# A change to a kernel

A Trainium2 kernel in raw Bass. Each change is traced through the code before it is run; then its result is given, and at the end why.

## The kernel

This version passes the check below. Parts that the changes do not touch are left out, as marked.

~~~python
from contextlib import ExitStack
import numpy as np
import concourse.bass as bass
from concourse import mybir
F32 = mybir.dt.float32
F32R = mybir.dt.float32r
U32 = mybir.dt.uint32
ALU = mybir.AluOpType
ACT = mybir.ActivationFunctionType
AX = mybir.AxisListType.X
P = 128
HEADS = 16
HD = P // HEADS
E = 8
LN_X, LN_ATTN, LN_X1, LN_H = range(4)
LNS = 4
DVE_STEPS = 72
LAG_S2 = 16 + 8
LAG_PV = 12
EXP_RING = 4
SHIFT = 18
Y_AT = LAG_S2 + LAG_PV + 17
P_AT, PROJ_AT, LN2_AT, T2_AT, LOGITS_AT, ROUTE_AT, COUNT_AT = 2, 5, 10, 18, 20, 22, 29
# ... lines 24 to 33 stand in the diff
    def __init__(self, steps):
        self.steps, self.at = steps, 0
    def go_on(self, slot):
        while self.at <= slot:
            self.at = next(self.steps, END)
def is_row(row, n):
    return isinstance(row, int) and row == n
EPS = 1e-5
HG = 4
HJ = HEADS // HG
QR = 32
TILES = 32
REGION = (TILES + 1) * P
SLOT_TILES = TILES + E
RING = 8
Z, RESIDUAL, GATE, TOKEN = slice(0, P), slice(P, 2 * P), slice(2 * P, 3 * P), slice(3 * P, 3 * P + 1)
# ... lines 50 to 88 left out
def build(nc, a, out, scratch, slots):
    B, S, D = a["x"].shape
    NT = S // P
# ... lines 92 to 95 left out
    assert D == P and S == 512 and HT == 4 and NT == 4 and B * NT == TILES and SLOT_TILES % RING == 0
    with ExitStack() as ctx:
# ... lines 98 to 111 left out
        rep_w = sb("rep_w", [P, 2, HG, HJ, 4, HD])
# ... lines 113 to 117 left out
        cT = sb("cT", [P, B])
        cth = sb("cth", [P, B])
        mod_bc = sb("mod_bc", [P, 3, P])
        all_mod_cols = sb("all_mod_cols", [P, B, 2])
# ... lines 122 to 132 left out
        tanh_gateT = sb("tanh_gateT", [P, S])
        silu_qk = sb("silu_qk", [P, NT, 2 * P])
        after_silu = silu_qk[:, :, :].rearrange("p t n -> p (t n)").rearrange("p (r n) -> p r n", r=2)
        attnT = after_silu[:, 0]
# ... lines 137 to 156 left out
        mod, modt = (spare[0:B, n * 6 * P:(n + 1) * 6 * P] for n in range(2))
        x1 = sb("x1", [P, NT, P])
        vones = sb("vones", [P, NT, HEADS, QR])
        rounded = sb("rounded", [P, 2, S], F32R)
        kq_parts = sb("kq_parts", [P, 2 * HG, S], F32R)
# ... lines 162 to 206 left out
        bank = ctx.enter_context(nc.psum_tensor("bank", [P, 8, S], F32))
# ... lines 208 to 230 left out
        gate_ready = sem("gate_ready")
# ... lines 232 to 236 left out
        qT_ready = sem("qT_ready")
        kT_ready = sem("kT_ready")
# ... lines 239 to 242 left out
        attn_mm = sem("attn_mm")
        gated = sem("gated")
# ... lines 245 to 250 left out
        rounded_ready = sem("rounded_ready")
        parts_ready = sem("parts_ready")
        quads_ready = sem("quads_ready")
        max_mm = sem("max_mm")
# ... lines 255 to 264 left out
        y_ready = sem("y_ready")
# ... lines 266 to 288 left out
        w_loaded = sem("w_loaded")
        z_landed = [sem(f"z_landed{r}") for r in range(RING)]
        z_mm = sem("z_mm")
        zT_done = sem("zT_done")
        w1_copied = sem("w1_copied")
        up_mm = sem("up_mm")
        gelu_done = sem("gelu_done")
        down_mm = sem("down_mm")
        y_scaled = sem("y_scaled")
        y_done = sem("y_done")
        out_stored = [sem(f"out_stored{r}") for r in range(RING)]
        N_LOADS = 12
# ... lines 301 to 306 stand in the diff
        def _(sp):
            def load(dst, src):
                sp.dma_start(dst, src).then_inc(loaded, 16)
            sp.dma_start(cT[:, :], a["cT"]).then_inc(c_loaded, 16)
            sp.dma_start(wmod, a["wmod"]).then_inc(c_loaded, 16)
            def load_x(row):
                sp.dma_start(x[:, :, :], a["x"][bass.ds(row, 1)].rearrange("a (t p) d -> p (a t) d", p=P))\
                    .then_inc(x_landed, 16)
            def mod_rows(row, first, count):
                return scratch[bass.ds(row, 1), first * P:(first + count) * P]
            def load_mod(row):
                sp.dma_start(mod_bc[:, :, :], mod_rows(row, GA, 3).rearrange("a (m d) -> a m d", d=P)
# ... lines 319 to 365 left out
            with sp.Fori(1, B - 2) as i:
                softmax_row(i, True, True)
            softmax_row(B - 2, True, False)
            softmax_row(B - 1, True, False)
            sp.wait_ge(yT_ready, HG * B)
# ... lines 371 to 375 left out
            for e in range(E):
                at = sp.value_load(pads_at[0:1, e:e + 1], min_val=0, max_val=E * REGION)
                sp.dma_start(slots[bass.ds(at, P), :], pads).then_inc(padded, 16)
# ... lines 379 to 381 left out
            def load_z(n, r):
                at = sp.value_load(tile_at[0:1, bass.ds(n, 1)], min_val=0, max_val=E * REGION)
                sp.dma_start(z_in[:, r, :], slots[bass.ds(at, P), :]).then_inc(z_landed[r], 16)
# ... lines 385 to 393 left out
        def _(pool):
# ... lines 395 to 398 left out
            def pause(k, n):
                pool.wait_ge(paused[k], n + 1)
                nc.gpsimd.tensor_tensor(pauses[:, k:k + 1], minus_half[:, 0:1], minus_half[:, 1:2], ALU.mult)                    .then_inc(paused[k], 1)
# ... lines 402 to 404 left out
            def query_blocks(row, c):
                if c < 2:
                    pool.wait_ge(qT_ready, row + 1)
                else:
                    pool.wait_ge(unit_mm, row * UNITS + 5 * (c - 1))
                nc.gpsimd.tensor_tensor(q_blocks[:, c % 2], qT[:, c * P:(c + 1) * P].unsqueeze(1)
                                        .broadcast_to([P, HEADS, P]),
                                        const("head_mask").unsqueeze(2).broadcast_to([P, HEADS, P]), ALU.mult)\
                    .then_inc(blocks_ready, 1)
            def modulate(row):
                pool.wait_ge(norm_ready, row * LNS + LN_X1 + 1)
                pool.wait_ge(mod_landed, 32 * row + 32)
                if not is_row(row, 0):
                    pool.wait_ge(carried, 2 * row)
                nc.gpsimd.tensor_tensor(h[:, :, :], norm[:, :, :],
                                        mod_bc[:, CB - GA, :].unsqueeze(1).broadcast_to([P, NT, P]), ALU.mult)\
                    .then_inc(pool_step, 1)
                pool.wait_ge(pool_step, row + 1)
                nc.gpsimd.tensor_tensor(h[:, :, :], h[:, :, :],
                                        mod_bc[:, SB - GA, :].unsqueeze(1).broadcast_to([P, NT, P]), ALU.add)\
                    .then_inc(h_ready, 1)
            def query_quads(row, g):
                pool.wait_ge(parts_ready, row * 2 * HG + 2 * g + 2)
                nc.gpsimd.tensor_tensor(q_quads[:, g], kq_parts[:, 2 * g + 1, :].bitcast(F32).unsqueeze(1)
                                        .broadcast_to([P, HJ, S]),
                                        const("quad_mask").unsqueeze(2).broadcast_to([P, HJ, S]), ALU.mult)\
                    .then_inc(quads_ready, 1)
            def cross(row):
# ... lines 433 to 437 left out
                for d0, d1 in ((0, hd2), (hd2, 0)):
                    nc.gpsimd.tensor_tensor(crosses[:, :, :, d0:d0 + hd2], heads[:, :, :, d1:d1 + hd2],
                                            sin[:, :, :, d0:d0 + hd2].broadcast_to([P, NT, 2 * HEADS, hd2]), ALU.mult)\
                        .then_inc(crossed, 1)
            def finish(row):
                pool.wait_ge(norm2_ready, row + 1)
                pool.wait_ge(gb_landed, 16 * row + 16)
                nc.gpsimd.tensor_tensor(rows[:, :, RESIDUAL], h_kept[:, :, :], rows[:, :, GATE], ALU.mult)\
                    .then_inc(kept_step, 1)
                pool.wait_ge(kept_step, row + 1)
                nc.gpsimd.tensor_tensor(rows[:, :, RESIDUAL], rows[:, :, RESIDUAL], x1_kept[:, :, :], ALU.add)\
# ... lines 449 to 456 left out
            def softmax_row(before, after, ahead):
                if after is not None:
                    query_blocks(after, 2)
                if before is not None:
                    rsqrt(var2_ready, rstd2_ready, before + 1)
                if after is not None:
                    query_blocks(after, 3)
                if before is not None:
                    finish(before)
                if after is not None:
                    rsqrt(var_ready, rstd_ready, after * LNS + LN_ATTN + 1)
                if before is not None:
                    scatter(before)
                if after is not None:
                    rsqrt(var_ready, rstd_ready, after * LNS + LN_X1 + 1)
                    modulate(after)
                    rsqrt(var_ready, rstd_ready, after * LNS + LN_H + 1)
                if ahead is not None:
                    rsqrt(var_ready, rstd_ready, ahead * LNS + LN_X + 1)
                if after is not None:
                    query_quads(after, 0)
                    query_quads(after, 1)
                if ahead is not None:
                    cross(ahead)
                if after is not None:
# ... lines 482 to 491 stand in the diff
            query_blocks(0, 0)
            query_blocks(0, 1)
            softmax_row(None, 0, 1)
            softmax_row(None, 1, 2)
            with pool.Fori(1, B - 2) as i:
                softmax_row(i - 1, i + 1, i + 2)
            softmax_row(B - 3, B - 1, None)
            softmax_row(B - 2, None, None)
            softmax_row(B - 1, None, None)
            pool.wait_ge(y_transposed, HG * B)
            nc.gpsimd.memset(pads, 0.0).then_inc(pads_ready, 1)
            pool.wait_ge(pads_ready, 1)
            nc.gpsimd.memset(pads[:, TOKEN].bitcast(U32), B * S).then_inc(pads_ready, 1)
            def scatter_out(n, r):
                pool.wait_ge(y_done, n + 1)
                pause(1, n)
                pool.indirect_dma_start(out_rows, bass.IndirectOffsetOnAxis(ap=z_in[:, r, TOKEN].bitcast(U32), axis=0),
                                        y_tile[:, r % 4, :], None, bounds_check=B * S - 1, oob_is_err=False)\
# ... lines 510 to 514 left out
        def _(act):
# ... lines 516 to 518 left out
            def copy_T(row, n, dst, b, w, bias):
                act.wait_ge(transposed, row * 3 + n + 1)
                nc.scalar.activation(dst[:, :], bank[:, b, :], ACT.Identity, scale=w, bias=bias).then_inc(hT_ready, 1)
            def inputs(row):
                yield T_X_AT + 1
                act.wait_ge(mod_landed, 32 * row + 32)
                copy_T(row, 0, pT, 0, mod_cols[:, 1:2], mod_cols[:, 0:1])
                for t in range(NT):
                    yield QKV_AT[t] + 1
                    act.wait_ge(qkv_mm, row * NT + t + 1)
                    nc.scalar.activation(tanh_qk[:, t, :], bank[:, t % 2, 0:2 * P], ACT.Tanh, scale=0.5)
                    nc.scalar.activation(v[:, t, :], bank[:, t % 2, 2 * P:3 * P], ACT.Identity)
                    nc.scalar.activation(v_heads[:, t].rearrange("p q (j n) -> p q j n", j=HJ)[:, :, :, 0:HD], bank[:, t % 2, 2 * P:3 * P].rearrange(
                        "p (q j d) -> p q j d", q=HG, d=HD), ACT.Identity).then_inc(tanh_ready, 1)
                yield GATE_AT + 1
                act.wait_ge(gate_mm, row + 1)
                nc.scalar.activation(tanh_gateT[:, :], bank[:, 0, :], ACT.Tanh, scale=0.5).then_inc(gate_ready, 1)
                yield T_QK_AT + 1
                act.wait_ge(q_transposed, row + 1)
                nc.scalar.activation(qT[:, :], bank[:, 0, :], ACT.Identity).then_inc(qT_ready, 1)
                yield T_QK_AT + 2
                act.wait_ge(k_transposed, row + 1)
                nc.scalar.activation(kT[:, :], bank[:, 1, :], ACT.Identity).then_inc(kT_ready, 1)
            def linear(row):
                yield T_ATTN_AT + 1
                copy_T(row, 1, pT, 7, ln_cols[:, 0:1], ln_cols[:, 1:2])
                yield T_H_AT + 1
                copy_T(row, 2, hT, 7, ln_cols[:, 2:3], ln_cols[:, 3:4])
            def keys(row):
                for r in range(2 * HG):
                    yield KEY_AT[r] + 1
                    act.wait_ge(qkproj_mm, row * 2 * HG + r + 1)
# ... lines 551 to 557 stand in the diff
                act.wait_ge(vproj_mm, row + 1)
                nc.scalar.activation(vones[:, :, :, 0:HD],
                                     bank[:, 4, :].rearrange("p (t h d) -> p t h d", h=HEADS, d=HD),
                                     ACT.Identity).then_inc(vones_ready, 1)
            def finish(row):
                yield P_AT + 1
                act.wait_ge(p_transposed, row * 2 + 1)
                nc.scalar.activation(pT[:, :], bank[:, 4, :], ACT.Identity).then_inc(pT_ready, 1)
                yield T2_AT + 1
                act.wait_ge(p_transposed, row * 2 + 2)
                nc.scalar.activation(pT[:, :], bank[:, 4, :], ACT.Identity, scale=ln_cols[:, 4:5],
                                     bias=ln_cols[:, 5:6]).then_inc(pT_ready, 1)
            def carry(row, has_before):
# ... lines 571 to 573 left out
                nc.scalar.activation(h_kept[:, :, :], h[:, :, :], ACT.Identity).then_inc(carried, 1)
                yield CARRY_AT + 2
                nc.scalar.activation(x1_kept[:, :, :], x1[:, :, :], ACT.Identity).then_inc(carried, 1)
            def softmax_row(i, *stages):
                stages = [Stage(steps) for steps in stages]
                for s in range(SLOTS):
                    for stage in stages:
                        stage.go_on(s)
                    if i is None:
                        continue
                    if s % 16 == SHIFT % 16 and SHIFT <= s < SHIFT + 16 * HG:
# ... lines 585 to 588 left out
                        nc.scalar.activation(shiftT[:, g % 2, :], bank[0:2 * HJ, 5, :], ACT.Identity)\
# ... lines 590 to 598 left out
                    if m >= 27 and m % 16 == 11:
                        g = (m - 27) // 16
                        act.wait_ge(pv_mm, i * HG * NT + NT * (g + 1))
                        nc.scalar.activation(yT[:, g, :], bank[:, 4, :], ACT.Identity).then_inc(yT_ready, 1)
# ... lines 603 to 605 left out
            softmax_row(None, linear(0), inputs(1), keys(0))
            softmax_row(0, values(0), carry(0, False), linear(1), inputs(2), keys(1))
            with act.Fori(1, B - 2) as i:
                softmax_row(i, finish(i - 1), values(i), carry(i, True), linear(i + 1), inputs(i + 2), keys(i + 1))
            softmax_row(B - 2, finish(B - 3), values(B - 2), carry(B - 2, True), linear(B - 1), keys(B - 1))
            softmax_row(B - 1, finish(B - 2), values(B - 1), carry(B - 1, True))
            softmax_row(None, finish(B - 1))
            def copy_z(n, r):
                act.wait_ge(z_mm, n + 1)
                nc.scalar.activation(zT[:, r % 2, :], bank[:, r % 2, 0:P], ACT.Identity, scale=ln_cols[:, 4:5],
# ... lines 616 to 630 left out
        def _(pe):
            mm = nc.tensor.matmul
            pe.wait_ge(silu_c, 2)
            mm(bank[0:B, 0, :], cth[:, :], wmod[:, 0:S], start=True, stop=True)
            for n in range(2):
                mm(bank[:, 3, n * B:(n + 1) * B], wmod[:, n * P:(n + 1) * P], cth[:, :], start=True, stop=True)
            mm(bank[0:B, 1, 0:2 * P], cth[:, :], wmod[:, S:6 * P], start=True, stop=True).then_inc(mod_mm, 1)
            pe.wait_ge(loaded, 16 * N_LOADS)
            mm(bank[:, 2, 0:P], gate1_wT[:, :], gate2_w[:, :], start=True, stop=True).then_inc(gate_w_mm, 1)
            pe.wait_ge(prepared, PREPARED)
            def tile(T, t):
                return T[:, t * P:(t + 1) * P]
            def transpose_tiles(b, src, signal):
# ... lines 644 to 655 stand in the diff
                    if n == 0:
                        pe.wait_ge(blocks_ready, row * NT + c + 1)
                    q = max(n - 1, 0)
                    last = mm(bank[:, 6 + u % 2, :].rearrange("p (h n) -> p h n", n=P), tile(kT, c),
                              q_blocks[:, c % 2].rearrange("p (q j) n -> p j q n", j=4)[:, q], start=True, stop=True)
                last.then_inc(unit_mm, 1)
# ... lines 662 to 670 stand in the diff
                pe.wait_ge(unit_taken, row * UNITS + min(5 * (c + 1), UNITS))
                if c >= 1:
                    mm(bank[:, 5, 0:P], state[:, c - 1, :], tile(qT, c), start=True, stop=False,
                       skip_group_check=True)
                for n in range(4):
                    for q in range(HG):
                        last = mm(bank[QR * q:QR * (q + 1), 5, 0:P], v_heads[:, c, q, QR * n:QR * (n + 1)],
# ... lines 678 to 683 stand in the diff
                if core is not None:
                    pe.wait_ge(max_taken, core * NQ + NQ)
                elif row:
                    pe.wait_ge(kT_ready, row)
                transpose_tiles(0, lambda t: norm[:, t, :], transposed)
                for t in range(NT):
                    yield QKV_AT[t]
                    if t == 0:
                        pe.wait_ge(hT_ready, row * 3 + 1)
                    if t >= 2:
                        pe.wait_ge(silu_ready, row * NT + t - 1)
                    mm(bank[:, t % 2, 0:3 * P], tile(pT, t), attn_w[:, 0:3 * P], start=True, stop=True)\
                        .then_inc(qkv_mm, 1)
                yield GATE_AT
                pe.wait_ge(silu_ready, row * NT + NT - 1)
                mm(bank[:, 0, :], attn_w[:, 3 * P:4 * P], pT[:, :], start=True, stop=True).then_inc(gate_mm, 1)
                yield T_QK_AT
                pe.wait_ge(rot_ready, row + 1)
                pe.wait_ge(gate_ready, row + 1)
# ... lines 703 to 718 stand in the diff
                yield T_ATTN_AT
                pe.wait_ge(norm_ready, row * LNS + LN_ATTN + 1)
                transpose_tiles(7, lambda t: norm[:, t, :], transposed)
                yield OUT_AT
                pe.wait_ge(hT_ready, row * 3 + 2)
                for t in range(NT):
                    last = mm(tile(bank[:, 6, :], t), tile(pT, t), attn_wo[:, :], start=True, stop=True)
                last.then_inc(out_mm, 1)
# ... lines 727 to 740 stand in the diff
                pe.wait_ge(hT_ready, row * 3 + 3)
                if has_before:
                    pe.wait_ge(x2_ready, row)
                for t in range(NT):
                    last = mm(tile(bank[:, 4, :], t), tile(hT, t), msa_w[:, 2 * P:3 * P], start=True, stop=True)
                last.then_inc(vproj_mm, 1)
            def transpose_y(row, g, b):
                pe.wait_ge(yT_ready, row * HG + g + 1)
                for t in range(NT):
                    last = nc.tensor.transpose(tile(bank[:, b, :], t), tile(yT[:, g], t), ident)
                last.then_inc(y_transposed, 1)
            def outputs(row):
                for g in range(HG - 1):
                    yield Y_AT + 16 * g
                    pe.wait_ge(shiftT_ready, row * HG + min(g + 3, HG))
                    if g >= 1:
                        pe.wait_ge(y_ready, row * HG + g)
                    transpose_y(row, g, 5)
            def finish(row, has_next):
# ... lines 760 to 762 left out
                pe.wait_ge(y_ready, row * HG + HG)
# ... lines 764 to 766 left out
                for t in range(NT):
                    last = mm(tile(bank[:, 4, :], t), tile(pT, t), proj_w[:, :], start=True, stop=True)
# ... lines 769 to 771 left out
                if has_next:
                    pe.wait_ge(vones_ready, row + 2)
                transpose_tiles(4, lambda t: rows[:, t, Z], p_transposed)
                yield LOGITS_AT
                pe.wait_ge(pT_ready, row * 2 + 2)
                for t in range(NT):
                    last = mm(bank[:, 4, t * E:(t + 1) * E], tile(pT, t), router_w[:, :], start=True, stop=True)
                last.then_inc(logits_mm, 1)
                yield COUNT_AT
                pe.wait_ge(routed, row + 1)
                flat = onehot[:, :, :].rearrange("p t e -> p (t e)")
                mm(bank[:, 4, P:P + NT * E], const("causal"), flat, start=True, stop=True)
# ... lines 784 to 797 stand in the diff
                pe.wait_ge(shift_ready, i * HG + g + 1)
# ... lines 799 to 805 stand in the diff
                    last = mm(tile(bank[0:2 * HJ, 5, :], t), shift[:, g, t].rearrange("p j s -> p (j s)"),
                              ident_r[:, :], start=True, stop=True)
                last.then_inc(shift_mm, 1)
            def shifted_scores(i, m):
                g, t, j = m // (NT * HJ), m // HJ % NT, m % HJ
                if m % 16 == 0:
                    pe.wait_ge(shift_landed[g % 2], i * 16 * HJ * 2 + 16 * HJ * (g // 2 + 1))
                if m >= 2:
                    pe.wait_ge(exp_ready, i * NQ + m - 1)
                mm(bank[:, 2 + m % 2, :], tile(k_part(g), t), q_quads[:, g, j],
                   start=True, stop=True).then_inc(s2_mm, 1)
            def weighted_values(i, n, has_before):
# ... lines 818 to 825 left out
                        if has_before:
                            pe.wait_ge(counts_taken, i)
                last = mm(bank[QR * j:QR * (j + 1), 4, :], vones[:, t, HJ * g + j, :],
                          exps[:, w % EXP_RING, j, :], start=t == 0, stop=t == NT - 1)
                if j == HJ - 1:
                    last.then_inc(pv_mm, 1)
            def softmax_row(i, has_before, has_next, *stages):
                stages = [Stage(steps) for steps in stages]
                for s in range(SLOTS):
                    for stage in stages:
                        stage.go_on(s)
# ... lines 837 to 843 stand in the diff
                        shifted_scores(i, s - LAG_S2)
                    if 0 <= s - LAG_S2 - LAG_PV:
                        weighted_values(i, s - LAG_S2 - LAG_PV, has_before)
                for stage in stages:
                    stage.go_on(END - 1)
            softmax_row(None, False, True, inputs(0, None))
            softmax_row(None, False, True, linear(0, None), inputs(1, None), keys(0))
            softmax_row(0, False, True, values(0, False), linear(1, 0), outputs(0), inputs(2, 0), keys(1))
            with pe.Fori(1, B - 2) as i:
# ... lines 853 to 859 stand in the diff
                k, r = k + r // RING, r % RING
                pe.wait_ge(z_landed[r], 16 * (k + 1))
                nc.tensor.transpose(bank[:, r % 2, 0:P], z_in[:, r, Z], ident).then_inc(z_mm, 1)
            def expert_of(n):
                return pe.value_load(expert[0:1, bass.ds(n, 1)], min_val=0, max_val=E - 1)
            def up(n, r, is_first):
                pe.wait_ge(w1_copied, n + 1)
                pe.wait_ge(zT_done, n + 1)
                if not is_first:
                    pe.wait_ge(gelu_done, n - 1)
                for t in range(HT):
                    last = mm(tile(bank[:, 2 + r % 2, :], t), tile(w1_tile[:, r % 2], t), zT[:, r % 2, :],
                              start=True, stop=True)
                last.then_inc(up_mm, 1)
            def down(n, r, is_first):
# ... lines 875 to 878 left out
                for t in range(HT):
                    last = mm(bank[:, 6 + r % 2, 0:P], tile(geluT[:, r % 2], t),
# ... lines 881 to 903 left out
        def _(dve):
            V = nc.vector
            dve.wait_ge(silu_c, 1)
            V.scalar_tensor_tensor(cth[:, :], cth[:, :], 1.0, cT[:, :], ALU.add, ALU.mult).then_inc(silu_c, 1)
            V.memset(rep_w[:, :, :, :, :, :].rearrange("p a b c d e -> p (a b c d e)"), 0.0).then_inc(prepared, 1)
# ... lines 909 to 913 left out
            V.tensor_scalar(mod[:, 0:S], bank[0:B, 0, :], 0.5, None, ALU.mult).then_inc(mod_step, 1)
            V.tensor_scalar(mod[:, S:6 * P], bank[0:B, 1, 0:2 * P], 0.5, None, ALU.mult).then_inc(mod_step, 1)
            dve.wait_ge(mod_step, 2)
            for n, m in enumerate((1, 4)):
                V.tensor_scalar(mod[:, m * P:(m + 1) * P], mod[:, m * P:(m + 1) * P], 1.0, None, ALU.add)\
                    .then_inc(mod_step, 1)
            for n, m in enumerate((2, 5)):
                V.tensor_scalar(modt[:, m * P:(m + 1) * P], mod[:, m * P:(m + 1) * P], 0.0, 2.0, ALU.is_ge,
                                ALU.mult).then_inc(mod_step, 1)
            for n, m in enumerate((2, 5)):
                gate = mod[:, m * P:(m + 1) * P]
                dve.wait_ge(mod_step, 6 + 3 * n)
                V.scalar_tensor_tensor(gate, gate, -1.0, gate, ALU.mult, ALU.max).then_inc(mod_step, 1)
# ... lines 927 to 929 left out
                V.scalar_tensor_tensor(gate, modt[:, m * P:(m + 1) * P], -1.0, gate, ALU.add, ALU.mult)\
                    .then_inc(mod_step, 1)
            V.tensor_scalar(all_mod_cols[:, :, 0], bank[:, 3, 0:B], 0.5, None, ALU.mult).then_inc(mod_step, 1)
            V.tensor_scalar(all_mod_cols[:, :, 1], bank[:, 3, B:2 * B], 0.5, 1.0, ALU.mult, ALU.add)\
# ... lines 934 to 939 left out
            for part in range(2):
                for g in range(HG):
                    src = msa_w[:, part * P + g * QR:part * P + (g + 1) * QR].rearrange("p (j d) -> p j d", d=HD)
                    V.tensor_copy(rep_w[:, part, g, :, 0:3, :], src.unsqueeze(2).broadcast_to([P, HJ, 3, HD]))\
# ... lines 944 to 952 left out
            def variances(at, src, eps, signal):
                for t in range(NT):
                    if t == 2:
                        yield at + 1
                    step(V.bn_stats(stats[:, t, :], src[:, t, :]))
                yield at + 2
# ... lines 959 to 961 left out
                step(V.tensor_tensor(mean, mean_e, mean_o, ALU.add))
                step(V.tensor_tensor(diff, mean_e, mean_o, ALU.subtract))
                step(V.tensor_tensor(var, var_e, var_o, ALU.add))
                settle()
                step(V.tensor_scalar(mean, mean, 0.5, None, ALU.mult))
                step(V.tensor_tensor(diff, diff, diff, ALU.mult))
                step(V.tensor_scalar(var, var, 1.0 / P, eps, ALU.mult, ALU.add))
                settle()
                V.scalar_tensor_tensor(vareps[:, :], diff, 0.25, var, ALU.mult, ALU.add).then_inc(signal, 1)
            def normalize(at, src, rstd_signal, count, signal, dst=norm):
                dve.wait_ge(rstd_signal, count)
                for t in range(NT):
                    if t == 2:
                        yield at + 1
                    last = V.tensor_scalar(dst[:, t, 0:P], src[:, t, :], moments[:, 0, t:t + 1], rstd[:, t:t + 1],
                                           ALU.subtract, ALU.mult)
                last.then_inc(signal, 1)
            def layer_norm(row, n, src, eps, free, count):
                at = (LN_X_AT, LN_ATTN_AT, LN_X1_AT, LN_H_AT)[n]
                yield from variances(at, src, eps, var_ready)
                at += LN_SLOTS
                yield at
                if free is not None:
                    dve.wait_ge(free, count)
                yield from normalize(at, src, rstd_ready, row * LNS + n + 1, norm_ready)
            def tiles(b):
                return bank[:, b, :].rearrange("p (t n) -> p t n", n=P)
            def take_unit(row, c, n):
                u = 5 * c + (n if c < NT - 1 or n == 0 else n - 1)
                dve.wait_ge(unit_mm, row * UNITS + u + 1)
                if n == 1:
                    V.tensor_tensor(state[:, c, :], bank[:, 6 + u % 2, 0:P], const("blockdiag"), ALU.mult)\
                        .then_inc(unit_taken, 1)
                    if c >= 1:
                        dve.wait_ge(unit_taken, row * UNITS + u + 1)
                        V.tensor_tensor(state[:, c, :], state[:, c, :], state[:, c - 1, :], ALU.add)\
                            .then_inc(state_ready, 1)
                    return
                if n == 0 and c >= 1:
                    dve.wait_ge(attn_mm, row * NT + c)
                V.tensor_tensor(scores_m[:, max(n - 1, 0)],
# ... lines 1003 to 1008 stand in the diff
                yield from layer_norm(row, LN_X, x, EPS, *((None, 0) if is_row(row, 0) else (transposed, 3 * row)))
                for t in range(NT):
                    yield QKV_AT[t] + 2
                    dve.wait_ge(tanh_ready, row * NT + t + 1)
                    V.scalar_tensor_tensor(silu_qk[:, t, :], tanh_qk[:, t, :], 1.0, bank[:, t % 2, 0:2 * P],
                                           ALU.add, ALU.mult).then_inc(silu_ready, 1)
                yield ROPE_AT
                dve.wait_ge(silu_ready, row * NT + NT)
                step(V.tensor_tensor(rot[:, :, :].rearrange("p t (h d) -> p t h d", d=HD),
                                     silu_qk[:, :, :].rearrange("p t (h d) -> p t h d", d=HD),
                                     const("cos").rearrange("p (t d) -> p t d", d=HD).unsqueeze(2)
                                     .broadcast_to([P, NT, 2 * HEADS, HD]), ALU.mult))
                yield ROPE_AT + 4
# ... lines 1022 to 1040 stand in the diff
                yield X1_AT
                dve.wait_ge(out_mm, row + 1)
                dve.wait_ge(mod_landed, 32 * row + 32)
                step(V.tensor_tensor(x1_gated, tiles(6), mod_bc[:, 0, :].unsqueeze(1).broadcast_to([P, NT, P]), ALU.mult))
                yield X1_AT + 1
                settle()
                if not is_row(row, 0):
                    dve.wait_ge(carried, 2 * row)
                V.tensor_tensor(x1[:, :, :], x1_gated, x[:, :, :], ALU.add).then_inc(x1_ready, 1)
                yield LN_X1_AT
                dve.wait_ge(x1_ready, row + 1)
                yield from layer_norm(row, LN_X1, x1, EPS, None, 0)
                yield LN_H_AT
                dve.wait_ge(h_ready, row + 1)
                yield from layer_norm(row, LN_H, h, EPS, None, 0)
            def keys(row, core):
                for r in range(2 * HG):
                    yield KEY_AT[r] + 2
# ... lines 1059 to 1065 stand in the diff
            def divide(row, g, b):
                heads = slice(g * HJ, (g + 1) * HJ)
                dve.wait_ge(y_transposed, row * HG + g + 1)
                sums = bank[:, b, :].rearrange("p (t h r) -> p t h r", h=HJ, r=QR)
                step(V.reciprocal(recip[:, :, heads], sums[:, :, :, HD]))
                settle()
                V.tensor_tensor(y[:, :, :].rearrange("p t (h d) -> p t h d", d=HD)[:, :, heads], sums[:, :, :, 0:HD],
                                recip[:, :, heads].unsqueeze(3).broadcast_to([P, NT, HJ, HD]), ALU.mult)\
                    .then_inc(y_ready, 1)
            def outputs(row):
                for g in range(HG - 1):
                    yield Y_AT + 16 * g + 1
                    divide(row, g, 5)
            def finish(row):
# ... lines 1080 to 1084 left out
                V.tensor_tensor(h_kept[:, :, :], tiles(4), h_kept[:, :, :], ALU.add).then_inc(x2_ready, 1)
                yield LN2_AT
                dve.wait_ge(x2_ready, row + 1)
                yield from variances(LN2_AT, h_kept, EPS, var2_ready)
                yield LN2_AT + LN_SLOTS
                dve.wait_ge(gb_landed, 16 * row + 16)
                yield from normalize(LN2_AT + LN_SLOTS, h_kept, rstd2_ready, row + 1, norm2_ready, rows)
# ... lines 1092 to 1095 left out
                step(V.tensor_tensor(logits[:, :, :], bank[:, 4, 0:NT * E].rearrange("p (t e) -> p t e", e=E),
                                     router_b[:, :].unsqueeze(1).broadcast_to([P, NT, E]), ALU.add))
# ... lines 1098 to 1107 left out
                step(V.tensor_tensor(onehot[:, :, :], onehot[:, :, :], rank_bc, ALU.mult))
# ... lines 1109 to 1116 left out
                for t in range(NT):
                    if t % 2 == 1:
                        yield COUNT_AT + 1 + (t + 1) // 2
                    step(V.tensor_tensor(cum[:, t + 1, :], cum[:, t, :], bank[:, 4, 2 * P + t * E:2 * P + (t + 1) * E],
                                         ALU.add))
                    settle()
                V.tensor_tensor(place[:, :, :], cum[:, 0:NT, :],
                                bank[:, 4, P:P + NT * E].rearrange("p (t e) -> p t e", e=E), ALU.add)\
# ... lines 1125 to 1128 left out
                step(V.tensor_tensor(place[:, :, :], place[:, :, :], onehot[:, :, :], ALU.mult))
                yield COUNT_AT + 5
                settle()
                step(V.tensor_reduce(slot_f[:, :], place[:, :, :], AX, ALU.add))
# ... lines 1133 to 1143 left out
            def softmax_row(i, *stages):
                stages = [Stage(steps) for steps in stages]
                for s in range(SLOTS):
                    for stage in stages:
                        stage.go_on(s)
                    if i is not None and s < NQ:
# ... lines 1150 to 1159 left out
            softmax_row(None, linear(0), inputs(1), keys(0, None))
            softmax_row(0, linear(1), outputs(0), inputs(2), keys(1, 0))
            so_far = steps[1]
            with dve.Fori(1, B - 2) as i:
                steps[:] = [(i - 1) * DVE_STEPS + so_far, 0]
                softmax_row(i, finish(i - 1), linear(i + 1), outputs(i), inputs(i + 2), keys(i + 1, i))
                assert steps[1] == DVE_STEPS, steps
            steps[:] = [(B - 3) * DVE_STEPS + so_far, 0]
            softmax_row(B - 2, finish(B - 3), linear(B - 1), outputs(B - 2), keys(B - 1, B - 2))
            softmax_row(B - 1, finish(B - 2), outputs(B - 1))
            softmax_row(None, finish(B - 1))
# ... lines 1171 to 1176 left out
            V.tensor_scalar(pads_at[:, :], cum[:, 0, :], 1.0, None, ALU.add).then_inc(pads_at_ready, 1)
# ... lines 1178 to 1180 left out
            route(V.tensor_reduce(tiles_of[:, :], over[:, :, :], AX, ALU.add))
            route(V.tensor_tensor(square[:, :, :], tiles_of[:, :].unsqueeze(1).broadcast_to([P, E, E]),
                                  const("upto").rearrange("p (a b) -> p a b", b=E), ALU.mult))
            route(V.tensor_reduce(ends[:, :], square[:, :, :], AX, ALU.add))
# ... lines 1185 to 1187 left out
            V.tensor_reduce(expert_f[:, :], past[:, :, :], AX, ALU.add).then_inc(route_step, 1)
            count[0] += 1
            route(V.tensor_tensor(past_ends[:, :, :], past[:, :, :], ends_bc, ALU.mult))
            V.tensor_scalar(region[:, :], expert_f[:, :], float(REGION), None, ALU.mult).then_inc(route_step, 1)
# ... lines 1192 to 1194 left out
            route(V.scalar_tensor_tensor(region[:, :], first[:, :], float(P), region[:, :], ALU.mult, ALU.add))
# ... lines 1196 to 1202 left out
            def gate_y(k, r, is_first):
# ... lines 1204 to 1207 left out
                elif not is_first:
                    dve.wait_ge(out_stored[r + 4], 16 * k)
                V.tensor_tensor(y_tile[:, r % 4, :], bank[:, 6 + r % 2, 0:P], z_in[:, r, GATE], ALU.mult)\
                    .then_inc(y_scaled, 1)
                dve.wait_ge(y_scaled, n + 1)
                V.tensor_tensor(y_tile[:, r % 4, :], y_tile[:, r % 4, :], z_in[:, r, RESIDUAL], ALU.add)\
# ... lines 1214 to 1230 left out
def kernel(**inputs):
    import concourse.bacc as bacc
    from concourse.bass_utils import run_bass_kernel_spmd
# ... lines 1234 to 1252 left out
~~~

## The check

Each version is built for the chip and then run in the instruction-level simulator with its race detector on. The run must end, and the outputs must be finite and agree with the reference within bounds. A version can fail by a data race, a semaphore race, a deadlock, NaN or inf, wrong values, a read of memory that it has not written, or a refusal by the build. The simulator fills memory that was never written with NaN and refuses most reads of bytes that still belong to an earlier tile. The race detector takes semaphore waits and drains, with what follows from them, as order. Queue order serves between TensorE's matmuls and transposes, except in the row-tile case below; on another engine it does not order a compute instruction's write after an earlier compute instruction's read, whatever the distance. It also counts as data races, when nothing orders them, two engines on one PSUM bank and 32-partition quadrant, reads included; two matmuls from different row tiles of one tiling mode into one bank and quadrant; and two Pool instructions in which different Q7 cores both read or both write the same 16 partitions, the cores being counted from each operand's start partition. A wait on an engine's compute instruction covers its earlier compute instructions. Most reads of SBUF or PSUM bytes last written under another tensor's name are refused, padding included.

## Change 1, to the kernel above

~~~diff
--- before.py
+++ after.py
@@ -24,10 +24,10 @@
 VALUES_AT = 8
 CARRY_AT = 28
 LN_SLOTS = 4
-CHUNK_AT, CHUNK_SLOTS, UNIT_AT, ATTEND_AT = 1, 8, (0, 1, 2, 4, 6), 8
-LN_ATTN_AT, T_ATTN_AT, OUT_AT, X1_AT, LN_X1_AT, LN_H_AT, T_H_AT = 35, 41, 43, 44, 46, 54, 60
-KEY_AT = (61, 62, 68, 69, 76, 77, 89, 90)
-LN_X_AT, T_X_AT, QKV_AT, GATE_AT, ROPE_AT, T_QK_AT = 61, 68, (70, 71, 73, 74), 76, 77, 83
+CHUNK_AT, UNIT_AT, ATTEND_AT = (86, 1, 9, 20), (0, 1, 2, 4, 6), 8
+LN_ATTN_AT, T_ATTN_AT, OUT_AT, X1_AT, LN_X1_AT, LN_H_AT, T_H_AT = 31, 37, 39, 40, 42, 50, 56
+KEY_AT = (58, 59, 66, 67, 74, 75, 88, 89)
+LN_X_AT, T_X_AT, QKV_AT, GATE_AT, ROPE_AT, T_QK_AT = 58, 65, (67, 68, 70, 71), 72, 74, 80
 END = 1000
 UNITS = 19
 class Stage:
@@ -301,6 +301,9 @@
         SA, CA, GA, SB, CB, GB = range(6)
         PREPARED = 1 + 4 + 2 + 2 * HG
         SLOTS = NQ + LAG_S2 + LAG_PV
+        KEYS_67 = 6
+        def key_bank(r):
+            return (6 if r < KEYS_67 else 0) + r % 2
         out_rows = out.rearrange("b s d -> (b s) d")
         block = ctx.enter_context(nc.Block())
         @block.sync
@@ -482,10 +485,9 @@
                     query_quads(after, 2)
                 if ahead is not None:
                     query_blocks(ahead, 0)
+                    query_blocks(ahead, 1)
                 if after is not None:
                     query_quads(after, 3)
-                if ahead is not None:
-                    query_blocks(ahead, 1)
             rsqrt(var_ready, rstd_ready, 1)
             pool.wait_ge(loaded, 16 * N_LOADS)
             cross(0)
@@ -551,7 +553,7 @@
                     if r >= 2:
                         act.wait_ge(parts_ready, row * 2 * HG + r - 1)
                     sel = const(("k_sel", "q_sel")[r % 2])
-                    nc.scalar.activation(rounded[:, r % 2, :], bank[:, 6 + r % 2, :], ACT.Identity,
+                    nc.scalar.activation(rounded[:, r % 2, :], bank[:, key_bank(r), :], ACT.Identity,
                                          scale=sel[:, 0:1], bias=sel[:, 2:3]).then_inc(rounded_ready, 1)
             def values(row):
                 yield VALUES_AT + 1
@@ -644,12 +646,12 @@
                 for t in range(NT):
                     last = nc.tensor.transpose(tile(bank[:, b, :], t), src(t), ident)
                 last.then_inc(signal, 1)
-            def unit(row, c, n, core):
+            def unit(row, c, n):
                 u = 5 * c + (n if c < NT - 1 or n == 0 else n - 1)
                 if u >= 2:
                     pe.wait_ge(unit_taken, row * UNITS + u - 1)
-                elif core is not None:
-                    pe.wait_ge(parts_ready, (core + 1) * 2 * HG)
+                elif not is_row(row, 0):
+                    pe.wait_ge(parts_ready, (row - 1) * 2 * HG + KEYS_67)
                 if n == 1:
                     last = mm(bank[:, 6 + u % 2, 0:P], rot[:, c, P:2 * P], v[:, c, :], start=True, stop=True)
                 else:
@@ -662,9 +664,11 @@
             def attend(row, c, core):
                 if c >= 1:
                     pe.wait_ge(gated, row * NT + c)
-                elif core is not None and not is_row(core, 0):
-                    pe.wait_ge(y_ready, (core - 1) * HG + HG - 1)
-                if core is not None and c == 2:
+                elif is_row(row, 1):
+                    pe.wait_ge(gated, NT)
+                elif not is_row(row, 0):
+                    pe.wait_ge(y_ready, (row - 2) * HG + HG - 1)
+                if core is not None and c == NT - 1:
                     pe.wait_ge(shiftT_ready, core * HG + 1)
                 if c >= 2:
                     pe.wait_ge(state_ready, row * (NT - 2) + c - 1)
@@ -678,6 +682,15 @@
                                   scores_m[:, n, q, :],
                                   start=c == 0 and n == 0, stop=n == 3, skip_group_check=True)
                 last.then_inc(attn_mm, 1)
+            def chunk(row, c, core):
+                for n in range(5):
+                    if n != 1 or c < NT - 1:
+                        yield CHUNK_AT[c] + UNIT_AT[n]
+                        if c == n == 0:
+                            pe.wait_ge(kT_ready, row + 1)
+                        unit(row, c, n)
+                yield CHUNK_AT[c] + ATTEND_AT
+                attend(row, c, core)
             def inputs(row, core):
                 yield T_X_AT
                 pe.wait_ge(norm_ready, row * LNS + LN_X + 1)
@@ -703,16 +716,10 @@
                 transpose_tiles(0, lambda t: rot[:, t, 0:P], q_transposed)
                 yield T_QK_AT + 1
                 transpose_tiles(1, lambda t: rot[:, t, P:2 * P], k_transposed)
+                yield from chunk(row, 0, None)
             def linear(row, core):
-                for c in range(NT):
-                    for n in range(5):
-                        if n != 1 or c < NT - 1:
-                            yield CHUNK_AT + CHUNK_SLOTS * c + UNIT_AT[n]
-                            if c == n == 0:
-                                pe.wait_ge(kT_ready, row + 1)
-                            unit(row, c, n, core)
-                    yield CHUNK_AT + CHUNK_SLOTS * c + ATTEND_AT
-                    attend(row, c, core)
+                for c in range(1, NT):
+                    yield from chunk(row, c, core)
                 yield LN_ATTN_AT - 1
                 pe.wait_ge(gated, row * NT + NT)
                 transpose_tiles(6, lambda t: tile(attnT, t), attn_transposed)
@@ -727,14 +734,16 @@
                 yield T_H_AT
                 pe.wait_ge(norm_ready, row * LNS + LN_H + 1)
                 transpose_tiles(7, lambda t: norm[:, t, :], transposed)
-            def keys(row):
+            def keys(row, has_ahead=True):
                 for r in range(2 * HG):
                     yield KEY_AT[r]
                     if r == 0:
                         pe.wait_ge(hT_ready, row * 3 + 3)
                     if r >= 2:
                         pe.wait_ge(parts_ready, row * 2 * HG + r - 1)
-                    mm(bank[:, 6 + r % 2, :], rep_w[:, 1 - r % 2, r // 2].rearrange("p j c d -> p (j c d)"),
+                    if r >= KEYS_67 and has_ahead:
+                        pe.wait_ge((qT_ready, kT_ready)[r % 2], row + 2)
+                    mm(bank[:, key_bank(r), :], rep_w[:, 1 - r % 2, r // 2].rearrange("p j c d -> p (j c d)"),
                        hT[:, :], start=True, stop=True).then_inc(qkproj_mm, 1)
             def values(row, has_before):
                 yield VALUES_AT
@@ -784,14 +793,14 @@
                 mm(bank[:, 4, 2 * P:2 * P + NT * E], const("ones"), flat, start=True, stop=True).then_inc(counted, 1)
             def k_part(g):
                 return kq_parts[:, 2 * g, :]
-            def max_scores(i, a, has_next):
+            def max_scores(i, a):
                 g, j, t = a // (HJ * NT), a // NT % HJ, a % NT
                 if j == t == 0:
                     pe.wait_ge(quads_ready, i * HG + g + 1)
                 if a >= 2:
                     pe.wait_ge(max_taken, i * NQ + a - 1)
-                elif has_next:
-                    pe.wait_ge((qT_ready, kT_ready)[a], i + 2)
+                else:
+                    pe.wait_ge(parts_ready, i * 2 * HG + KEYS_67 + 1 + a)
                 mm(bank[:, a % 2, :], tile(q_quads[:, g, j], t), k_part(g), start=True, stop=True)\
                     .then_inc(max_mm, 1)
             def shift_rows(i, g, has_next):
@@ -799,7 +808,7 @@
                 if g >= 1:
                     pe.wait_ge(shiftT_ready, i * HG + g)
                 if has_next and g < 2:
-                    pe.wait_ge(gated, (i + 1) * NT + (2, NT)[g])
+                    pe.wait_ge(gated, (i + 1) * NT + (3, NT)[g])
                 if g == HG - 1:
                     pe.wait_ge(y_ready, i * HG + 1)
                 for t in range(NT):
@@ -837,7 +846,7 @@
                     if i is None:
                         continue
                     if s < NQ:
-                        max_scores(i, s, has_next)
+                        max_scores(i, s)
                     if s % 16 == SHIFT % 16 and SHIFT <= s < SHIFT + 16 * HG:
                         shift_rows(i, (s - SHIFT) // 16, has_next)
                     if 0 <= s - LAG_S2 < NQ:
@@ -853,7 +862,7 @@
                 softmax_row(i, True, True, finish(i - 1, True), values(i, True), linear(i + 1, i), outputs(i),
                             inputs(i + 2, i), keys(i + 1))
             softmax_row(B - 2, True, True, finish(B - 3, True), values(B - 2, True), linear(B - 1, B - 2),
-                        outputs(B - 2), keys(B - 1))
+                        outputs(B - 2), keys(B - 1, False))
             softmax_row(B - 1, True, False, finish(B - 2, True), values(B - 1, True), outputs(B - 1))
             softmax_row(None, True, False, finish(B - 1, False))
             def transpose_z(k, r):
@@ -1003,6 +1012,18 @@
                                 bank[:, 6 + u % 2, :].rearrange("p (h n) -> p h n", n=P),
                                 const("causal").unsqueeze(1).broadcast_to([P, 4, P]), ALU.mult)\
                     .then_inc(unit_taken, 1)
+            def chunk(row, c):
+                for n in range(5):
+                    if n != 1 or c < NT - 1:
+                        yield CHUNK_AT[c] + UNIT_AT[n] + 1
+                        take_unit(row, c, n)
+                yield CHUNK_AT[c] + ATTEND_AT + 1
+                if c == 0:
+                    dve.wait_ge(gate_ready, row + 1)
+                dve.wait_ge(attn_mm, row * NT + c + 1)
+                at = slice(c * P, (c + 1) * P)
+                V.scalar_tensor_tensor(attnT[:, at], tanh_gateT[:, at], 1.0, bank[:, 5, 0:P], ALU.add, ALU.mult)\
+                    .then_inc(gated, 1)
             def inputs(row):
                 yield LN_X_AT
                 dve.wait_ge(x_landed, 16 * row + 16)
@@ -1022,19 +1043,10 @@
                 settle()
                 dve.wait_ge(crossed, 2 * row + 2)
                 V.tensor_tensor(rot[:, :, :], rot[:, :, :], tanh_qk[:, :, :], ALU.add).then_inc(rot_ready, 1)
+                yield from chunk(row, 0)
             def linear(row):
-                for c in range(NT):
-                    for n in range(5):
-                        if n != 1 or c < NT - 1:
-                            yield CHUNK_AT + CHUNK_SLOTS * c + UNIT_AT[n] + 1
-                            take_unit(row, c, n)
-                    yield CHUNK_AT + CHUNK_SLOTS * c + ATTEND_AT + 1
-                    if c == 0:
-                        dve.wait_ge(gate_ready, row + 1)
-                    dve.wait_ge(attn_mm, row * NT + c + 1)
-                    at = slice(c * P, (c + 1) * P)
-                    V.scalar_tensor_tensor(attnT[:, at], tanh_gateT[:, at], 1.0, bank[:, 5, 0:P],
-                                           ALU.add, ALU.mult).then_inc(gated, 1)
+                for c in range(1, NT):
+                    yield from chunk(row, c)
                 yield LN_ATTN_AT
                 dve.wait_ge(attn_transposed, row + 1)
                 yield from layer_norm(row, LN_ATTN, tiles(6), 4 * EPS, None, 0)
@@ -1059,7 +1071,7 @@
                     if core is not None and r % 2 == 0:
                         dve.wait_ge(s2_mm, core * NQ + 16 * (r // 2 + 1))
                     dve.wait_ge(rounded_ready, row * 2 * HG + r + 1)
-                    V.scalar_tensor_tensor(kq_parts[:, r, :], bank[:, 6 + r % 2, :],
+                    V.scalar_tensor_tensor(kq_parts[:, r, :], bank[:, key_bank(r), :],
                                            const(("k_sel", "q_sel")[r % 2])[:, 1:2],
                                            rounded[:, r % 2, :].bitcast(F32), ALU.mult, ALU.add)\
                         .then_inc(parts_ready, 1)
~~~

### Trace

1. The diff, in order.
- Constants: chunk starts become 86, 1, 9, 20; LN_ATTN to T_H move 4 slots earlier; KEY_AT and the LN_X to T_QK slots move earlier.
- `key_bank`: r = 0..5 use banks 6/7, r = 6, 7 use banks 0/1.
- Pool: `query_blocks(ahead, 1)` goes before `query_quads(after, 3)`.
- ACT `keys`: reads `key_bank(r)`.
- PE `unit`: first two units wait on `parts_ready`.
- PE `attend`: new waits for c = 0 and c = 3 (bank 5).
- PE/DVE `chunk`: chunk 0 goes to `inputs`, chunks 1..3 stay in `linear`.
- PE `keys`: r >= 6 waits `qT_ready`/`kT_ready`.
- `max_scores`: a < 2 waits `parts_ready`.
- `shift_rows`: `gated` 2 becomes 3.
- Call `keys(B - 1, False)`; DVE `keys` reads `key_bank(r)`.

2. Slots. NQ is not printed, but `a // (HJ * NT)` over HG groups gives 64, so SLOTS = 100. Chunk 0 has units at 86, 87, 88, 90, 92 and attend at 94, with DVE one slot later, 95 at most. LN_X at 58 normalizes at 62 and 63, before T_X at 65. LN_H at 50 ends at 55, before T_H at 56 and key 0 at 58. LN_ATTN ends at 36, before T_ATTN at 37. All fit.

3. Banks 6 and 7 under the early chunk 0. In trip i, `inputs(i + 2)` issues u = 0 at 86 on bank 6. Keys of row i+1 used 6/7 for r = 0..5. The wait is `(row - 1) * 2 * HG + KEYS_67` = (i+1)*8+6, so r = 5 has been consumed by DVE, which itself waited `rounded_ready`, covering ACT's read. Row 0 skips the wait and has no earlier keys. Row 1 waits for 6, supplied by `keys(0)` in the same prologue pass (PE 75, DVE 77). Units u >= 2 wait for `row * UNITS + u - 1`. That holds across the row boundary too: u = 5 at slot 1 needs count 4, from DVE slot 91 or later. Nothing else prints a use of 6/7 between 86 and slot 30; the next is the attn transpose, behind `gated` 4.

4. Banks 0 and 1 for r = 6, 7. Could these overwrite q/k transposes not yet copied? `pe.wait_ge((qT_ready, kT_ready)[r % 2], row + 2)` with row = i+1 asks i+3, which is row i+2's copy. For `keys(B - 1, False)` the last users are the max scores of B-2; key 6 waits `parts_ready` of r = 4, issued by DVE at slot 76, after its s < 64 max instructions, and a wait on an engine's compute instruction covers its earlier compute instructions. Closed.

5. Leaving those banks: `max_scores` a = 0 waits i*8+7, a = 1 waits i*8+8. With six parts counted before, 7 is r = 6 (bank 0) and 8 is r = 7 (bank 1). Dropping the qT/kT wait costs nothing, because r = 6, 7 already carried it. The next T_X on bank 0 waits all 64 `max_taken`. For row 1 it waits `kT_ready` 1, and keys(0) r = 6 comes later, at 88 against 65.

6. Bank 5. Users in trip i: attends of row i+1 at 9, 17, 28; shifts at 18, 34, 50, 66; y transposes at 53, 69, 85; attend 0 of row i+2 at 94.
- Attend 0 waits `(row - 2) * HG + HG - 1` = 4i+3, the divide of g = 2. The y transposes themselves waited for all four shiftT copies. Row 1 waits `gated` 4, the end of row 0. Row 2 waits 3.
- Shift 0 at 18 waits (i+1)*4+3, that is chunks 0, 1, 2 gated; the third comes from DVE slot 18, fed by PE 17.
- Attend 3 at 28 waits `shiftT_ready` 4i+1. Shift 1 at 34 waits `gated` 4 and shiftT 1.
The fourth y group belongs to `finish`, whose bank lines are left out; the projection printed there uses bank 4.

7. Accumulation in bank 5: c >= 1 starts with the state matmul `start=True`, and c = 0 starts each quadrant at n = 0. The interposed shift and y matmuls fall between closed attends, so no open sum has its written bits cleared, as the Trainium skill on PSUM warns.

8. Pool order: could the PE stop on blocks? Pool runs quads 0, quads 1, cross(ahead), quads 2, blocks 0, blocks 1, quads 3. Quads 2 needs parts 6 (DVE 77). Blocks need `qT_ready` (ACT 81), which needs `rot_ready` (DVE 78), which needs `crossed`, earlier in Pool. Quads 3 needs parts 8, which needs keys 6 and 7 at PE 88, 89; PE passed unit 0 at 86 with blocks 0, already earlier in Pool. No cycle. Left in the old order, nothing here would depend on it except c = 1, read at slot 1.

9. `q_blocks` reuse: ahead's c = 0, 1 overwrite after's c = 2, 3. `qT_ready` follows `q_transposed`, issued on PE after those units at 9 to 26. For c = 2, `unit_mm` row*19+5 is chunk 0's five units; c = 3 needs 10. Right.

10. Other cross-stage waits. DVE key r = 6 needs `s2_mm` 64, last issued at PE 87; DVE is at 90. GATE at 72 needs silu t = 2 at DVE 72, from ACT 71. DVE unit n = 0 for c = 2 waits attn count 2, from PE slot 9. Chunk 3 at 20 waits blocks 3, behind `var2` from about DVE slot 12. Nothing points forward.

11. SBUF lifetimes. `attnT` is the first half of `silu_qk`; chunk 0 writes it at 95. DVE's own read by `rot` is settled before `rot_ready`, and cross completion is awaited through `crossed`. It stays live until the transpose at 30; the next silu write is at 69, after `attn_transposed`. Whether another view in the omitted declarations uses that half during slots 0 to 9 is not printed. `state[:, 0]`, `scores_m`, `kT`, `v_heads` and `tanh_gateT` are each rewritten behind a PE signal issued after the last attend of the older row; `state` reads by DVE are covered by `state_ready`.

12. DVE bookkeeping: `chunk` calls no `step`, so the assertion on 72 is unaffected; settles count in traced order. LN_ATTN now overlaps routing at slots 30 to 34, whose temporaries are partly left out; the printed ones (`cum`, `place`, `onehot`, `slot_f`) differ from `stats`, `moments` and `vareps`. Pool places rsqrt for ATTN before scatter, so DVE's rstd wait at 35 does not depend on routing.

13. Ends: `inputs(B - 1)` runs at i = B-3 and `linear(B - 1, B - 2)` after it; row B-1 has no ahead. Counts close. The riskiest new access is key r = 6 on bank 0, closed by `pe.wait_ge((qT_ready, kT_ready)[r % 2], row + 2)` going in and `KEYS_67 + 1 + a` coming out. No fault was found on the printed lines, and a pass is forecast; what risk is left sits in omitted aliases.

Verdict before the run: it passes the check (chance of passing: 86 in 100).

### Result

The version passed the check.

## Why change 1 passed

A near version failed with a data race:

~~~text
PsumBankConflict: PSUM bank conflict (core 0): PE WRITE(bank) and the earlier DVE READ(bank) both use PSUM bank 0, partitions 0-31, and nothing orders them: the earlier instruction is DVE instruction #1588 and engine PE is only synchronized with DVE instructions through #1585.
[cut]
~~~

From that version to this one:

~~~diff
--- before.py
+++ after.py
@@ -794,5 +794,5 @@
             def k_part(g):
                 return kq_parts[:, 2 * g, :]
-            def max_scores(i, a, has_next):
+            def max_scores(i, a):
                 g, j, t = a // (HJ * NT), a // NT % HJ, a % NT
                 if j == t == 0:
@@ -800,6 +800,6 @@
                 if a >= 2:
                     pe.wait_ge(max_taken, i * NQ + a - 1)
-                elif has_next:
-                    pe.wait_ge(parts_ready, i * 2 * HG + 2 * HG)
+                else:
+                    pe.wait_ge(parts_ready, i * 2 * HG + KEYS_67 + 1 + a)
                 mm(bank[:, a % 2, :], tile(q_quads[:, g, j], t), k_part(g), start=True, stop=True)\
                     .then_inc(max_mm, 1)
@@ -847,5 +847,5 @@
                         continue
                     if s < NQ:
-                        max_scores(i, s, has_next)
+                        max_scores(i, s)
                     if s % 16 == SHIFT % 16 and SHIFT <= s < SHIFT + 16 * HG:
                         shift_rows(i, (s - SHIFT) // 16, has_next)
~~~

The weak spot is keys r = 6 and 7, moved by `key_bank(r)` to banks 0 and 1, where `max_scores` of the same row writes next. DVE's `kq_parts` instruction still reads those banks. The present line waits on every row: `parts_ready` at i*8+7 for a = 0 (r = 6, bank 0) and i*8+8 for a = 1 (r = 7, bank 1).

The near version waited for all eight parts, but only under `elif has_next`. Row B-1 has no next row, so it lacked the wait. Its `quads_ready` wait for g = 0 guarantees only parts count 2, and PE's own wait at key 7 reaches count 6, the r = 5 instruction. Likely #1585 is that instruction, at DVE slot 77. The divide at 86 shows two DVE instructions, and r = 6 at 90 would then be #1588, the unordered read of bank 0. The message does not name the row.

The rule, from the check and the Trainium skill on PSUM, is that two engines on one bank and quadrant need an order. Before the change all keys used banks 6 and 7, so a `has_next` guard for the q/k copies sufficed.

On a chip. No chip run of this version is shown, and a pass in the simulator leaves that open.

The trace in hindsight. Step 5 decided it: it paired 7 with r = 6 on bank 0 and 8 with r = 7 on bank 1, and step 13 named that wait as the exit. Neither says that the `else` now also covers row B-1, the point where the near version broke.

One number is false. Step 12: "LN_ATTN now overlaps routing at slots 30 to 34"; `LN_ATTN_AT` is 31, so the printed overlap is 31 to 34. Step 6 is also too broad in "The y transposes themselves waited for all four shiftT copies": `min(g + 3, HG)` asks for three at g = 0 and for four only at g = 1 and 2, which still puts attend 0 after all four.

Steps 6, 11 and 12 left doubts resting on omitted lines: the bank of the fourth y group, other views of `silu_qk`, and the routing temporaries. The pass settles these for the simulator only. Step 2's NQ was inferred from the index arithmetic.

To carry over. When a matmul's output moves to another PSUM bank, check that the bank's next writer waits for the new reader on every row. A guard such as `has_next`, written for the old occupant, may skip the last one.
